# Weight-split schedule for the later head quads and first quad, and halved square accumulator on GpSimd

A Trainium2 kernel in raw Bass, reviewed for correctness before it was run.

## The reference

~~~python
import numpy as np
import jax
import jax.numpy as jnp
def _softmax(x, axis=-1):
    return jax.nn.softmax(x, axis=axis)
def _gelu(x):
    return jax.nn.gelu(x, approximate=True)
def _silu(x):
    return jax.nn.silu(x)
def _sigmoid(x):
    return jax.nn.sigmoid(x)
def _layernorm(x, axis=-1, eps=1e-05):
    m = jnp.mean(x, axis=axis, keepdims=True)
    v = jnp.var(x, axis=axis, keepdims=True)
    return (x - m) / jnp.sqrt(v + eps)
def _scatter_add(tgt, idx, src, axis=0):
    return tgt.at[idx].add(src)
def _segment_sum(src, seg, n):
    return jax.ops.segment_sum(src, seg, n)
kernel_name = 'mk_seq_postln_d1_jaxref_r8_9eb48a'
def setup_inputs(seed: int=0):
    np.random.seed(seed)
    _w = jnp.asarray
    def _L0_attn_setup():
        import jax, jax.numpy as jnp
        import numpy as np
        H = 32
        D = 64
        BS = 32
        LAYER_IDX = 0
        NUM_LAYERS = 32
        EPS = 1e-05
        def _decay_buffers():
            base = 1.0 / 2.0 ** (8.0 / H)
            rate = base ** (jnp.arange(H, dtype=jnp.float32) + 1.0)
            factor = 1.0 - LAYER_IDX / (NUM_LAYERS - 1 + 1e-05) + 1e-05
            slope = (rate * factor)[:, None, None]
            r = jnp.arange(BS, dtype=jnp.float32) + 1.0
            query_decay = jnp.exp(-slope * r[:, None])
            key_decay = jnp.exp(-slope * (BS - r[:, None]))
            dd = r[:, None] - r[None, :]
            dd = slope * dd[None, :, :]
            dd = jnp.where(dd >= 0, -dd, -jnp.inf)
            diagonal_decay = jnp.exp(dd)[None]
            block_decay = jnp.exp(-slope * BS)
            return (slope, query_decay, key_decay, diagonal_decay, block_decay)
        def _rmsnorm(x, w):
            v = jnp.mean(x.astype(jnp.float32) ** 2, axis=-1, keepdims=True)
            return (x * jax.lax.rsqrt(v + EPS)).astype(x.dtype) * w
        key = jax.random.key(seed)
        ks = jax.random.split(key, 4)
        b, s, hid = (2, 512, 256)
        return {'hidden_states': jax.random.normal(ks[0], (b, s, hid), jnp.float32), 'qkv_w': jax.random.normal(ks[1], (3 * H * D, hid), jnp.float32) * 0.02, 'out_w': jax.random.normal(ks[2], (hid, H * D), jnp.float32) * 0.02, 'gate_w': jax.random.normal(ks[3], (H * D, hid), jnp.float32) * 0.02, 'norm_w': jnp.ones((H * D,), jnp.float32)}
    _L0_attn_in = _L0_attn_setup()
    def _L0_ffn_setup():
        import jax, jax.numpy as jnp
        import numpy as np
        E, K, H, F = (64, 6, 256, 96)
        G, KG = (8, 4)
        SHARED_F = 96
        SCALE = 2.5
        T = 2 * 128
        CAP = 2 * (T * K // E)
        def _grouped_topk(logits, bias):
            scores = jax.nn.sigmoid(logits.astype(jnp.float32))
            scores_b = scores + bias[None, :]
            gs = scores_b.reshape(-1, G, E // G)
            group_scores = jnp.sum(jax.lax.top_k(gs, 2)[0], axis=-1)
            gidx = jax.lax.top_k(group_scores, KG)[1]
            rows = jnp.arange(group_scores.shape[0])[:, None]
            group_mask = jnp.zeros_like(group_scores).at[rows, gidx].set(1.0)
            score_mask = jnp.repeat(group_mask, E // G, axis=-1) > 0
            tmp = jnp.where(score_mask, scores_b, -jnp.inf)
            topk_ids = jax.lax.top_k(tmp, K)[1]
            topk_w = jnp.take_along_axis(scores, topk_ids, axis=-1)
            topk_w = topk_w / jnp.sum(topk_w, axis=-1, keepdims=True)
            return (topk_w * SCALE, topk_ids)
        def _routed_moe(x, topk_w, topk_ids, w_gate, w_up, w_down):
            Tn = x.shape[0]
            flat_e = topk_ids.reshape(-1)
            order = jnp.argsort(flat_e)
            se = flat_e[order]
            pos = jnp.arange(Tn * K) - jnp.searchsorted(se, se, side='left')
            tok = order // K
            valid = pos < CAP
            slot = jnp.where(valid, pos, CAP)
            buf = jnp.zeros((E, CAP + 1, H), x.dtype).at[se, slot].set(x[tok])[:, :CAP]
            h = jax.nn.silu(jnp.einsum('ech,ehf->ecf', buf, w_gate)) * jnp.einsum('ech,ehf->ecf', buf, w_up)
            out = jnp.einsum('ecf,efh->ech', h, w_down)
            gathered = out[se, jnp.minimum(pos, CAP - 1)] * valid.astype(x.dtype)[:, None]
            w = topk_w.reshape(-1)[order].astype(x.dtype)[:, None]
            return jax.ops.segment_sum(gathered * w, tok, num_segments=Tn)
        key = jax.random.key(seed)
        ks = jax.random.split(key, 9)
        s = 0.02
        return dict(hidden_states=jax.random.normal(ks[0], (2, 128, H), jnp.float32), gate_w=jax.random.normal(ks[1], (H, E), jnp.float32) * s, bias=jax.random.normal(ks[2], (E,), jnp.float32) * s, w_gate=jax.random.normal(ks[3], (E, H, F), jnp.float32) * s, w_up=jax.random.normal(ks[4], (E, H, F), jnp.float32) * s, w_down=jax.random.normal(ks[5], (E, F, H), jnp.float32) * s, ws_gate=jax.random.normal(ks[6], (H, SHARED_F), jnp.float32) * s, ws_up=jax.random.normal(ks[7], (H, SHARED_F), jnp.float32) * s, ws_down=jax.random.normal(ks[8], (SHARED_F, H), jnp.float32) * s)
    _L0_ffn_in = _L0_ffn_setup()
    _d = {'L0_attn_hidden_states': _L0_attn_in['hidden_states'], 'L0_attn_qkv_w': _L0_attn_in['qkv_w'], 'L0_attn_out_w': _L0_attn_in['out_w'], 'L0_attn_gate_w': _L0_attn_in['gate_w'], 'L0_attn_norm_w': _L0_attn_in['norm_w'], 'L0_ffn_gate_w': _L0_ffn_in['gate_w'], 'L0_ffn_bias': _L0_ffn_in['bias'], 'L0_ffn_w_gate': _L0_ffn_in['w_gate'], 'L0_ffn_w_up': _L0_ffn_in['w_up'], 'L0_ffn_w_down': _L0_ffn_in['w_down'], 'L0_ffn_ws_gate': _L0_ffn_in['ws_gate'], 'L0_ffn_ws_up': _L0_ffn_in['ws_up'], 'L0_ffn_ws_down': _L0_ffn_in['ws_down']}
    _x0 = _d['L0_attn_hidden_states']
    _d['L0_attn_hidden_states'] = jax.random.normal(jax.random.fold_in(jax.random.key(seed), 1), (16, 256, 256), dtype=_x0.dtype)
    del _x0
    return _d
def reference(L0_attn_hidden_states, L0_attn_qkv_w, L0_attn_out_w, L0_attn_gate_w, L0_attn_norm_w, L0_ffn_gate_w, L0_ffn_bias, L0_ffn_w_gate, L0_ffn_w_up, L0_ffn_w_down, L0_ffn_ws_gate, L0_ffn_ws_up, L0_ffn_ws_down):
    def _L0_attn_ref(hidden_states, qkv_w, out_w, gate_w, norm_w):
        import jax, jax.numpy as jnp
        import numpy as np
        H = 32
        D = 64
        BS = 32
        LAYER_IDX = 0
        NUM_LAYERS = 32
        EPS = 1e-05
        def _decay_buffers():
            base = 1.0 / 2.0 ** (8.0 / H)
            rate = base ** (jnp.arange(H, dtype=jnp.float32) + 1.0)
            factor = 1.0 - LAYER_IDX / (NUM_LAYERS - 1 + 1e-05) + 1e-05
            slope = (rate * factor)[:, None, None]
            r = jnp.arange(BS, dtype=jnp.float32) + 1.0
            query_decay = jnp.exp(-slope * r[:, None])
            key_decay = jnp.exp(-slope * (BS - r[:, None]))
            dd = r[:, None] - r[None, :]
            dd = slope * dd[None, :, :]
            dd = jnp.where(dd >= 0, -dd, -jnp.inf)
            diagonal_decay = jnp.exp(dd)[None]
            block_decay = jnp.exp(-slope * BS)
            return (slope, query_decay, key_decay, diagonal_decay, block_decay)
        def _rmsnorm(x, w):
            v = jnp.mean(x.astype(jnp.float32) ** 2, axis=-1, keepdims=True)
            return (x * jax.lax.rsqrt(v + EPS)).astype(x.dtype) * w
        b, s, hid = hidden_states.shape
        nb = s // BS
        _, qd, kd, dd, bd = _decay_buffers()
        qkv = jax.nn.silu(hidden_states @ qkv_w.T)
        qkv = qkv.reshape(b, s, H, 3 * D)
        q, k, v = jnp.split(qkv, 3, axis=-1)
        def to_blocks(t):
            return t.transpose(0, 2, 1, 3).reshape(b, H, nb, BS, D).transpose(2, 0, 1, 3, 4)
        qb, kb, vb = (to_blocks(q), to_blocks(k), to_blocks(v))
        qd_ = qd[None]
        kd_ = kd[None]
        bd_ = bd[None]
        def step(state, blk):
            qi, ki, vi = blk
            aw = jnp.einsum('bhid,bhjd->bhij', qi, ki) * dd
            intra = jnp.einsum('bhij,bhjd->bhid', aw, vi)
            inter = jnp.einsum('bhid,bhde->bhie', qi * qd_, state)
            new_state = state * bd_ + jnp.einsum('bhsd,bhse->bhde', ki * kd_, vi)
            return (new_state, intra + inter)
        state0 = jnp.zeros((b, H, D, D), hidden_states.dtype)
        _, ys = jax.lax.scan(step, state0, (qb, kb, vb))
        attn = ys.transpose(1, 2, 0, 3, 4).reshape(b, H, s, D)
        attn = attn.transpose(0, 2, 1, 3).reshape(b, s, H * D)
        attn = _rmsnorm(attn, norm_w)
        gate = jax.nn.sigmoid(hidden_states @ gate_w.T)
        return gate * attn @ out_w.T
    def _L0_ffn_ref(hidden_states, gate_w, bias, w_gate, w_up, w_down, ws_gate, ws_up, ws_down):
        import jax, jax.numpy as jnp
        import numpy as np
        E, K, H, F = (64, 6, 256, 96)
        G, KG = (8, 4)
        SHARED_F = 96
        SCALE = 2.5
        T = 2 * 128
        CAP = 2 * (T * K // E)
        def _grouped_topk(logits, bias):
            scores = jax.nn.sigmoid(logits.astype(jnp.float32))
            scores_b = scores + bias[None, :]
            gs = scores_b.reshape(-1, G, E // G)
            group_scores = jnp.sum(jax.lax.top_k(gs, 2)[0], axis=-1)
            gidx = jax.lax.top_k(group_scores, KG)[1]
            rows = jnp.arange(group_scores.shape[0])[:, None]
            group_mask = jnp.zeros_like(group_scores).at[rows, gidx].set(1.0)
            score_mask = jnp.repeat(group_mask, E // G, axis=-1) > 0
            tmp = jnp.where(score_mask, scores_b, -jnp.inf)
            topk_ids = jax.lax.top_k(tmp, K)[1]
            topk_w = jnp.take_along_axis(scores, topk_ids, axis=-1)
            topk_w = topk_w / jnp.sum(topk_w, axis=-1, keepdims=True)
            return (topk_w * SCALE, topk_ids)
        def _routed_moe(x, topk_w, topk_ids, w_gate, w_up, w_down):
            Tn = x.shape[0]
            flat_e = topk_ids.reshape(-1)
            order = jnp.argsort(flat_e)
            se = flat_e[order]
            pos = jnp.arange(Tn * K) - jnp.searchsorted(se, se, side='left')
            tok = order // K
            valid = pos < CAP
            slot = jnp.where(valid, pos, CAP)
            buf = jnp.zeros((E, CAP + 1, H), x.dtype).at[se, slot].set(x[tok])[:, :CAP]
            h = jax.nn.silu(jnp.einsum('ech,ehf->ecf', buf, w_gate)) * jnp.einsum('ech,ehf->ecf', buf, w_up)
            out = jnp.einsum('ecf,efh->ech', h, w_down)
            gathered = out[se, jnp.minimum(pos, CAP - 1)] * valid.astype(x.dtype)[:, None]
            w = topk_w.reshape(-1)[order].astype(x.dtype)[:, None]
            return jax.ops.segment_sum(gathered * w, tok, num_segments=Tn)
        orig_shape = hidden_states.shape
        x = hidden_states.reshape(-1, H)
        router_logits = x @ gate_w
        topk_w, topk_ids = _grouped_topk(router_logits, bias)
        y = _routed_moe(x, topk_w, topk_ids, w_gate, w_up, w_down)
        shared = jax.nn.silu(x @ ws_gate) * (x @ ws_up) @ ws_down
        return (y + shared).reshape(orig_shape)
    x = L0_attn_hidden_states
    x = _layernorm(x + _L0_attn_ref(x, L0_attn_qkv_w, L0_attn_out_w, L0_attn_gate_w, L0_attn_norm_w), axis=-1)
    x = _layernorm(x + _L0_ffn_ref(x, L0_ffn_gate_w, L0_ffn_bias, L0_ffn_w_gate, L0_ffn_w_up, L0_ffn_w_down, L0_ffn_ws_gate, L0_ffn_ws_up, L0_ffn_ws_down), axis=-1)
    return x
_drawn_inputs = setup_inputs
def setup_inputs(seed=0):
    import zlib
    import numpy as np
    out = dict(_drawn_inputs(seed))
    spreads = {'L0_attn_norm_w': (1.0, 0.2)}
    factors = {'L0_ffn_gate_w': 8.0,
     'L0_ffn_bias': 8.0,
     'L0_ffn_w_gate': 8.0,
     'L0_ffn_w_up': 8.0,
     'L0_ffn_w_down': 8.0,
     'L0_ffn_ws_gate': 5.553,
     'L0_ffn_ws_up': 5.493,
     'L0_ffn_ws_down': 5.476}
    for name, (base, spread) in spreads.items():
        noise = np.random.default_rng([zlib.crc32(name.encode()), seed]).standard_normal(out[name].shape)
        drawn = base * np.exp(spread * noise) if base else spread * noise
        out[name] = jnp.asarray(drawn.astype(out[name].dtype))
    for name, factor in factors.items():
        out[name] = (out[name] * factor).astype(out[name].dtype)
    return out
~~~

## The kernel before

This version passed the check below.

Parts that the change does not touch are left out, as marked.

~~~python
import concourse.bass as bass
from concourse import mybir
from contextlib import ExitStack
F32 = mybir.dt.float32
F16 = mybir.dt.float16
U32 = mybir.dt.uint32
ALU = mybir.AluOpType
ACT = mybir.ActivationFunctionType
P = 128
SEQS, T, HID = 16, 256, 256
TOK = SEQS * T
HEADS, HD = 32, 64
INNER = HEADS * HD
QH = 4
NQ = HEADS // QH
STEPS = SEQS * NQ
NT = T // P
NC = HID // P
QW, GW, OW = NC * 3 * 256, NC * 256, 2 * HID
PREP = QW + GW + OW
W_SCALE = 1024.0
EPS = 1e-5
EXP, TOPK, GROUPS, TOPG, FF = 64, 6, 8, 4, 96
CAP = 2 * ((2 * 128) * TOPK // EXP)
ROUTE_SCALE = 2.5
PAIRS = EXP // 2
ROW = HID + EXP
BANDS = 112
BAND = 64
NEG = -1e30
FAR = 8192.0
RING = 8
AHEAD = 6
OUTBUF = 4
PAIR_W = 2 * 2 * NC * FF + 2 * HID
FIN = 2
FINALS = TOK // P // FIN
FACT = 4
SH = 256
LN1_LINKS, ROUTE_LINKS, FIND_LINKS = 3, 14, 5
PARTS = 4
PART = NC * 256
EARLY = 3
def parts_split(quad, part):
    steps = PARTS + 1 if quad < EARLY else 2
    before = quad * (PARTS + 1) if quad < EARLY else EARLY * (PARTS + 1) + (quad - EARLY) * 2
    return before + (part + 1 if quad < EARLY else (1 if part < PARTS else steps))
def split_ranges(quad):
    return [(i * PART, (i + 1) * PART) for i in range(PARTS)] if quad < EARLY else [(0, PARTS * PART)]
def wait(eng, sem, value):
    if not (isinstance(value, int) and value <= 0):
        eng.wait_ge(sem, value)
def wait_apart(eng, passed, *waits):
    for sem, v in waits:
        wait(eng, sem, v)
    eng.sem_inc(passed, 1)
class Chain:
    def __init__(self, eng, sem, before, passed=None):
        self.eng, self.sem, self.before, self.n, self.passed = eng, sem, before, 0, passed
    def link(self, instruction):
        self.n += 1
        instruction.then_inc(self.sem, 1)
        if self.passed is None:
            self.eng.wait_ge(self.sem, self.before + self.n)
        else:
            wait_apart(self.eng, self.passed, (self.sem, self.before + self.n))
def block_kernel(nc, x, xT, wprep, normw, decay, eye, tri, w_router, bias2, w_shared, w_shared_down,
                 w_experts, w_down, slot_consts, out):
    grows = nc.dram_tensor("gather_rows", (TOK, ROW), F32, kind="Internal").ap()
    sums = nc.dram_tensor("sums", (2 * TOK + P, HID), F32, kind="Internal").ap()
# ... lines 71 to 74 left out
    with ExitStack() as ctx:
        def sb(name, shape, dt=F32):
            return ctx.enter_context(nc.sbuf_tensor(f"sb_{name}", shape, dt))
        def sem(name):
            return ctx.enter_context(nc.semaphore(name))
        W = sb("W", [P, 2 * NQ * (QW + GW)], F16)
# ... lines 81 to 83 left out
        D = sb("D", [P, NQ, QH * T])
        nw = sb("nw", [P, HEADS // 2])
        xs = sb("xs", [P, NC * T])
        xh = sb("xh", [P, 2 * NC * T], F16)
        xl = sb("xl", [P, 2 * NC * T], F16)
        xn = sb("xn", [P, NT, HID])
        q32 = sb("q32", [P, 2, T])
        k32 = sb("k32", [P, 2, T])
        q2h = [sb(f"q2h{i}", [P, 2, 2, T], F16) for i in range(2)]
        q2l = [sb(f"q2l{i}", [P, 2, 2, T], F16) for i in range(2)]
        k2 = [sb(f"k2{i}", [P, 2, 2, T], F16) for i in range(2)]
        khB = sb("khB", [P, 2, T], F16)
        v32 = [sb(f"v32{i}", [P, NT, QH * HD]) for i in range(2)]
        gt = [sb(f"gt{i}", [P, 2 * T]) for i in range(2)]
        S = sb("S", [P, QH, T + P])
        y32 = sb("y32", [P, 2 * T])
        yh = sb("yh", [P, 2 * T], F16)
        yl = sb("yl", [P, 2 * T], F16)
        sq = sb("sq", [P, 2 * T])
        acc = sb("acc", [P, 2 * T])
        o32 = sb("o32", [P, NT, HID])
        z = sb("z", [P, NT, HID])
        ssv = sb("ssv", [P, NT])
        rstd1 = sb("rstd1", [P, NT])
        mhalf = sb("mhalf", [P, FIN])
        st6 = sb("st6", [P, 2, FIN, 6])
        mv = sb("mv", [P, FIN, 2])
        vv = sb("vv", [P, FIN])
        rstd2 = sb("rstd2", [P, FIN])
        nmr = sb("nmr", [P, FACT, FIN])
        frs = sb("frs", [P, FACT, FIN])
        fmv = sb("fmv", [P, FACT, FIN, 2])
        xr = sb("xr", [P, NT, ROW])
        x1T = sb("x1T", [P, NC, T])
        wr = sb("wr", [P, NC, EXP])
        wsh = sb("wsh", [P, NC, 2 * FF])
        wsd = sb("wsd", [FF, HID])
        b2 = sb("b2", [P, NT, EXP])
# ... lines 122 to 179 left out
        CHUNK = FIN * HID
# ... lines 181 to 190 left out
        pQ, pK, pV, pG, pS0, pS1, pC, pO = [
            ctx.enter_context(nc.psum_tensor(n, [P, 512], F32))
# ... lines 193 to 199 left out
        s_mhalf = sem("s_mhalf")
        s_part = [sem(f"s_part{i}") for i in range(PARTS)]
        s_stage = [sem(f"s_stage{i}") for i in range(2)]
        s_decay = [sem(f"s_decay{i}") for i in range(NQ)]
        s_wh, s_wl = sem("s_wh"), sem("s_wl")
        s_xin = sem("s_xin")
        s_xh = sem("s_xh")
        s_x = sem("s_x")
        s_xn = sem("s_xn")
        s_q, s_k, s_v, s_g = sem("s_q"), sem("s_k"), sem("s_v"), sem("s_g")
        s_qe, s_ke, s_ve, s_ge = sem("s_qe"), sem("s_ke"), sem("s_ve"), sem("s_ge")
        s_ql = sem("s_ql")
        s_q2 = sem("s_q2")
        s_k2 = sem("s_k2")
        s_S = sem("s_S")
        s_Sm = sem("s_Sm")
        s_C = sem("s_C")
        s_y = sem("s_y")
        s_yh, s_yl = sem("s_yh"), sem("s_yl")
        s_sq = sem("s_sq")
        s_acc = sem("s_acc")
        s_D = sem("s_D")
        s_oe = sem("s_oe")
        s_ss, s_sse = sem("s_ss"), sem("s_sse")
        s_rstd1 = sem("s_rstd1")
        s_ln1 = sem("s_ln1")
        s_z = sem("s_z")
        s_var, s_rstd2 = sem("s_var"), sem("s_rstd2")
        s_x1 = sem("s_x1")
        s_T, s_x1T = sem("s_T"), sem("s_x1T")
        s_r, s_th = sem("s_r"), sem("s_th")
        s_route = sem("s_route")
        s_mask, s_w = sem("s_mask"), sem("s_w")
        s_tile = [sem(f"s_tile{i}") for i in range(RING)]
        s_sho = sem("s_sho")
        s_cum, s_cume = sem("s_cum"), sem("s_cume")
        s_find = sem("s_find")
        s_rows = sem("s_rows")
        s_zero = sem("s_zero")
# ... lines 239 to 252 left out
        HALF = [(0, 64), (64, 128)]
# ... lines 254 to 266 left out
        def _(sp):
            def load_weights(Q):
                if Q >= 2:
                    sp.wait_ge(s_wl, parts_split(Q - 2, PARTS))
                sp.dma_start(stage[:, Q % 2, :], wprep[Q]).then_inc(s_stage[Q % 2], 16)
            def load_decays(Q):
                sp.dma_start(D[:, Q, :], decay[Q]).then_inc(s_decay[Q], 16)
            sp.dma_start(xs[:, :].rearrange("p (c n) -> p c n", c=NC), xT_t[0]).then_inc(s_xin, 16)
            for i in range(PARTS):
                sp.dma_start(stage[:, 0, i * PART:(i + 1) * PART], wprep[0][:, i * PART:(i + 1) * PART]).then_inc(s_part[i], 16)
            sp.dma_start(nw[:, :], normw).then_inc(s_nwin, 16)
            sp.dma_start(stage[:, 0, PARTS * PART:PREP], wprep[0][:, PARTS * PART:PREP]).then_inc(s_stage[0], 16)
            load_weights(1)
            load_decays(0)
# ... lines 281 to 328 left out
            with sp.Fori(0, PAIRS // RING - 1) as i:
                for r in range(RING):
                    before = RING * i + r
                    sp.wait_ge(s_md, before + 1)
                    load_pair(before + RING, r)
                    sp.wait_ge(s_sho, before + 1)
                    load_tile(before + RING, r)
            parts = [a.rearrange("(c k p) n -> c p k n", p=P, k=FIN) for a in (sums[0:TOK, :], sums[TOK:2 * TOK, :], out)]
# ... lines 337 to 346 left out
        def _(pe):
            def group(dst, terms, **kw):
                for i, (a, m) in enumerate(terms):
                    last = nc.tensor.matmul(dst, a, m, start=(i == 0), stop=(i == len(terms) - 1), **kw)
                return last
            PASSES = [(0, 0), (1, 0), (0, 1)]
            def tokens(b, part, c, t0, n):
                at = (b % 2) * (NC * T) + (c * T + t0)
                return (xh, xl)[part][:, bass.ds(at, n)]
            def weights(part, q, col, n):
                return Wv[:, part, q, col:col + n]
            def transposed(b, q, bank, cols):
# ... lines 359 to 362 left out
                return last
            def weights_split(b, q, part):
                if isinstance(b, int) and b == 0:
                    pe.wait_ge(s_wl, parts_split(q, part))
            def project_q(b, q, g):
                weights_split(b, q, 0)
                if q == 0:
                    pe.wait_ge(s_x, b + 1)
                wait(pe, s_qe, g)
                transposed(b, q, pQ, lambda c: c * 256).then_inc(s_q, 1)
            def project_k(b, q, g):
                weights_split(b, q, 1)
                wait(pe, s_ke, g)
                transposed(b, q, pK, lambda c: PART + c * 256).then_inc(s_k, 1)
            def project_v(b, q, g):
                weights_split(b, q, 2)
                wait(pe, s_ve, g)
                for t in range(NT):
                    last = group(pV[:, t * T:(t + 1) * T],
# ... lines 382 to 384 left out
            def project_gate(b, q, g):
                weights_split(b, q, 3)
                wait(pe, s_ge, g)
                transposed(b, q, pG, lambda c: 3 * PART + c * 256).then_inc(s_g, 1)
            def scores(q, h, u):
                if u == 0:
                    pe.wait_ge(s_q2, h + 1)
                    pe.wait_ge(s_k2, h + 1)
                    wait(pe, s_Sm, 2 * h)
                else:
                    pe.wait_ge(s_Sm, 2 * h + 1)
# ... lines 396 to 402 left out
            def attention(q, h):
                pe.wait_ge(s_Sm, 2 * h + 2)
                pe.wait_ge(s_ve, h + 1)
                wait(pe, s_sq, h)
                i = q % 2
                for u in range(2):
                    for t in range(NT):
                        for e in range(2):
                            head = 2 * u + e
                            last = nc.tensor.matmul(pC[64 * e:64 * e + 64, u * T + t * P:(u + 1) * T],
                                                    v32[i][:, t, head * HD:(head + 1) * HD],
                                                    S[:, head, 0:T] if t == 0 else S[:, head, T:T + P],
                                                    start=(t == 0), stop=(t == NT - 1))
                last.then_inc(s_C, 1)
            def output(b, q, h):
                pe.wait_ge(s_yl, h + 1)
                if q == 0:
                    wait(pe, s_oe, b)
                for u in range(2):
                    for t in range(NT):
                        for n, (w, y) in enumerate(PASSES):
                            last = nc.tensor.matmul(
                                pO[:, t * HID:(t + 1) * HID], (yh, yl)[y][:, u * T + t * P:u * T + (t + 1) * P],
                                Wo[:, w, q, u * HID:(u + 1) * HID], start=(q == 0 and u == 0 and t == 0 and n == 0),
                                stop=(q == NQ - 1 and u == 1 and n == 2), skip_group_check=True)
                last.then_inc(s_D, 1)
            def piece(b, q, h):
                if q in (1, 2, 3, 5):
                    wait(pe, s_sq, h)
                if q == 1:
                    pe.wait_ge(s_acc, 8 * b)
                    for t in range(NT):
                        last = group(pC[:, t:t + 1], [(acc[:, u * T + t * P:u * T + (t + 1) * P], ones[:, 0:1]) for u in range(2)])
                    last.then_inc(s_ss, 1)
                if q == 2:
                    pe.wait_ge(s_x1, b)
                    for t in range(NT):
                        for c in range(NC):
                            last = nc.tensor.transpose(pC[:, c * T + t * P:c * T + (t + 1) * P],
                                                       xr[:, t, c * P:(c + 1) * P], ident[:, :])
                    last.then_inc(s_T, 1)
                if q == 3:
                    pe.wait_ge(s_x1T, b)
                    for t in range(NT):
                        last = group(pC[:, t * EXP:(t + 1) * EXP],
                                     [(x1T[:, c, t * P:(t + 1) * P], wr[:, c, :]) for c in range(NC)])
                    last.then_inc(s_r, 1)
                if q == 5:
                    pe.wait_ge(s_mask, b)
                    nc.tensor.matmul(pC[0:EXP, 0:T], mask[:, 0, :], triu[:, 0:T], start=True, stop=False)
                    nc.tensor.matmul(pC[0:EXP, P:T], mask[:, 1, :], triu[:, 0:P], start=False, stop=True).then_inc(s_cum, 1)
            def bank_of_attention(b, q):
                done = {2: s_sse, 3: s_x1T, 4: s_th, 6: s_cume}.get(q)
# ... lines 456 to 487 left out
            def transpose_tokens(p, r):
                pe.wait_ge(s_tile[r], 16 * (p // RING + 1) if isinstance(p, int) else p * 2 + (16 - 2 * r))
                pe.wait_ge(s_gath[r], 16 * (p // RING + 1) if isinstance(p, int) else p * 2 + (16 - 2 * r))
                wait(pe, s_xgT, p - 1)
                for c in range(NC):
                    nc.tensor.transpose(pT[r % 2][:, SH + c * P:SH + (c + 1) * P], x1s[:, r, c * P:(c + 1) * P], ident[:, :])
# ... lines 494 to 497 left out
            def gate_up(p, r):
                pe.wait_ge(s_xgT, p + 1)
                pe.wait_ge(s_ring[r], 32 * (p // RING + 1) if isinstance(p, int) else p * 4 + (32 - 4 * r))
                wait(pe, s_mh, p - 1)
                for c in range(NC):
                    for e in range(2):
# ... lines 504 to 509 left out
            def transpose_inner(p, r):
                pe.wait_ge(s_mh, p + 1)
                wait(pe, s_mhT, p - 1)
                nc.tensor.transpose(pHT[r % 2][0:FF, 0:BANDS], mh[:, r % 2, :], ident[0:BANDS, 0:BANDS]).then_inc(s_mht, 1)
            def down(p, r):
                pe.wait_ge(s_mhT, p + 1)
                wait(pe, s_sho, p - 1)
                nc.tensor.matmul(pDn[r % 2][:, SH:SH + HID], sh[:, r % OUTBUF, :], wsd[:, :], start=True, stop=True)
                for e in range(2):
# ... lines 519 to 544 left out
        def _(act):
            def split_weights(Q, parts=range(PARTS + 1)):
                i = Q % 2
                if Q > 0 and 0 in parts:
                    act.wait_ge(s_stage[i], 16 * (Q // 2 + 1))
                for n, (a, z_) in enumerate(split_ranges(Q)):
                    if n not in parts:
                        continue
                    if Q == 0:
                        act.wait_ge(s_part[n], 16)
                    nc.scalar.activation(Wv[:, 0, Q, a:z_], stage[:, i, a:z_], ACT.Copy, scale=W_SCALE).then_inc(s_wh, 1)
                if PARTS not in parts:
                    return
                if Q == 0:
                    act.wait_ge(s_stage[i], 16)
                    act.wait_ge(s_nw, 1)
                for u in range(2):
                    a = QW + GW + u * HID
                    last = nc.scalar.activation(Wo[:, 0, Q, u * HID:(u + 1) * HID], stage[:, i, a:a + HID],
                                                ACT.Copy, scale=nw[:, 2 * Q + u:2 * Q + u + 1])
                last.then_inc(s_wh, 1)
            def act_q(q, g):
                act.wait_ge(s_q, g + 1)
                wait(act, s_q2, g)
                wait(act, s_S, 2 * (g - 1))
                nc.scalar.activation(q32[:, :, :], pQ[:, :].rearrange("p (u n) -> p u n", u=2), ACT.Silu, scale=1 / W_SCALE)
                for e, (a, z_) in enumerate(HALF):
# ... lines 572 to 575 left out
            def act_k(q, g):
                act.wait_ge(s_k, g + 1)
                wait(act, s_k2, g)
                a, b_ = [pK[lo:hi, :].rearrange("p (u n) -> p u n", u=2) for lo, hi in HALF]
                nc.scalar.activation(k32[:, :, :], pK[:, :].rearrange("p (u n) -> p u n", u=2), ACT.Silu, scale=1 / W_SCALE)
                nc.scalar.activation(k2[q % 2][0:64, :, 0, :], a, ACT.Silu, scale=1 / W_SCALE)
                nc.scalar.activation(k2[q % 2][0:64, :, 1, :], b_, ACT.Silu, scale=1 / W_SCALE)
                nc.scalar.activation(khB[64:128, :, :], b_, ACT.Silu, scale=1 / W_SCALE).then_inc(s_ke, 1)
            def act_v(q, g):
                act.wait_ge(s_v, g + 1)
                wait(act, s_C, g - 1)
                nc.scalar.activation(v32[q % 2][:, :, :].rearrange("p t n -> p (t n)"), pV[:, :], ACT.Silu,
                                     scale=1 / W_SCALE).then_inc(s_ve, 1)
            def act_gate(q, g):
                act.wait_ge(s_g, g + 1)
                wait(act, s_y, g - 1)
                nc.scalar.activation(gt[q % 2][:, :], pG[:, :], ACT.Tanh, scale=0.5 / W_SCALE).then_inc(s_ge, 1)
            def act_y(h):
                act.wait_ge(s_y, h + 1)
                wait(act, s_D, h)
                nc.scalar.activation(yh[:, :], y32[:, :], ACT.Copy).then_inc(s_yh, 1)
                wait(act, s_acc, h)
                nc.scalar.activation(sq[:, :], pC[:, :], ACT.Square).then_inc(s_sq, 1)
            def piece(b, q):
                if q == 3:
                    act.wait_ge(s_T, b)
                    nc.scalar.activation(x1T[:, :, :].rearrange("p c n -> p (c n)"), pC[:, :], ACT.Copy).then_inc(s_x1T, 1)
                if q == 4:
                    act.wait_ge(s_r, b)
                    nc.scalar.activation(th[:, :, :].rearrange("p t n -> p (t n)"), pC[:, 0:NT * EXP], ACT.Tanh,
                                         scale=0.5).then_inc(s_th, 1)
            def step(b, q):
                g = b * NQ + q
                if behind(b):
                    piece(b, q)
                early = isinstance(b, int) and b == 0 and q + 1 < EARLY
                if isinstance(b, int) and b == 0 and EARLY <= q + 1 < NQ:
                    split_weights(q + 1)
                if has(g):
                    act_q(q, g)
                if early:
                    split_weights(q + 1, (0, 1))
                if has(g - 2):
                    act_y(g - 2)
                if has(g):
# ... lines 621 to 626 left out
                    act_gate(q, g)
            act.wait_ge(s_xin, 16)
            nc.scalar.activation(xh[:, 0:NC * T], xs[:, :], ACT.Copy).then_inc(s_xh, 1)
            split_weights(0)
            sequences(act, step)
            def evacuate(p, r):
                act.wait_ge(s_mT, p + 1)
                wait(act, s_mgu, p - 1)
                bank = pT[r % 2][:, :].rearrange("p (s c n) -> p s c n", s=2, c=NC)
                nc.scalar.activation(xgT[:, r % 2, :, :], bank[:, 0, :, 0:BANDS], ACT.Copy)
                nc.scalar.activation(sxT[:, r % 2, :, :], bank[:, 1, :, :], ACT.Copy).then_inc(s_xgT, 1)
            def pairs(i):
                for r in range(RING):
                    p = RING * i + r
                    if not (isinstance(p, int) and p == PAIRS - 1):
                        evacuate(p + 1, (r + 1) % RING)
                    act.wait_ge(s_mgu, p + 1)
                    wait(act, s_mh, p - 1)
                    nc.scalar.activation(mhs[:, r % 2, :], pH[r % 2][0:BANDS, 0:FF], ACT.Silu)
                    nc.scalar.activation(shs[:, r % 2, :], pH[r % 2][0:FF, SH:SH + P], ACT.Silu).then_inc(s_mhs, 1)
                    if not (isinstance(p, int) and p < 1):
                        evacuate_inner(p - 1, (r - 1) % RING)
            def evacuate_inner(p, r):
                act.wait_ge(s_mht, p + 1)
                wait(act, s_md, p - 1)
                nc.scalar.activation(mhT[:, r % 2, :], pHT[r % 2][0:FF, 0:BANDS], ACT.Copy).then_inc(s_mhT, 1)
            evacuate(0, 0)
            pairs(0)
            with act.Fori(1, PAIRS // RING - 1) as i:
                pairs(i)
            pairs(PAIRS // RING - 1)
            evacuate_inner(PAIRS - 1, RING - 1)
            for c in range(FINALS):
                act.wait_ge(s_nm, c + 1)
                for k in range(FIN):
                    last = nc.scalar.activation(fo[c][:, k, :], f0[c][:, k, :], ACT.Identity,
                                                scale=frs[:, c % FACT, k:k + 1], bias=nmr[:, c % FACT, k:k + 1])
                last.then_inc(s_fo, 1)
        @block.vector
        def _(dve):
            def split_weights(Q, parts=range(PARTS + 1)):
                i = Q % 2
                for n, (a, z_) in enumerate(split_ranges(Q)):
                    if n not in parts:
                        continue
                    dve.wait_ge(s_wh, parts_split(Q, n))
                    nc.vector.scalar_tensor_tensor(Wv[:, 1, Q, a:z_], stage[:, i, a:z_], W_SCALE, Wv[:, 0, Q, a:z_],
                                                   ALU.mult, ALU.subtract).then_inc(s_wl, 1)
                if PARTS not in parts:
                    return
                dve.wait_ge(s_wh, parts_split(Q, PARTS))
                for u in range(2):
                    a = QW + GW + u * HID
                    cols = slice(u * HID, (u + 1) * HID)
                    last = nc.vector.scalar_tensor_tensor(Wo[:, 1, Q, cols], stage[:, i, a:a + HID],
                                                          nw[:, 2 * Q + u:2 * Q + u + 1], Wo[:, 0, Q, cols],
                                                          ALU.mult, ALU.subtract)
                last.then_inc(s_wl, 1)
            def gate(q, h):
                dve.wait_ge(s_C, h + 1)
                dve.wait_ge(s_ge, h + 1)
                nc.vector.scalar_tensor_tensor(y32[:, :], gt[q % 2][:, :], 1.0, pC[:, :], ALU.add, ALU.mult).then_inc(s_y, 1)
            def low_y(h):
                dve.wait_ge(s_yh, h + 1)
# ... lines 691 to 712 left out
            def norm_sums(b):
                f = (2 * W_SCALE) ** 2
                dve.wait_ge(s_ss, b)
                nc.vector.tensor_scalar(ssv[:, :], pC[:, 0:NT], f / INNER, f * EPS, ALU.mult, ALU.add).then_inc(s_sse, 1)
            def residual(b):
                chain = Chain(dve, s_ln1, LN1_LINKS * (b - 1), s_dve_passed)
# ... lines 719 to 793 left out
            def running_counts(b):
                dve.wait_ge(s_cum, b)
                nc.vector.tensor_scalar(cumb[:, 0:T], pC[0:EXP, 0:T], carry[:, 0:1], None, ALU.add).then_inc(s_cume, 1)
            def search(b):
                wait_apart(dve, s_dve_passed, (s_cume, b))
# ... lines 799 to 809 left out
            def step(b, q):
# ... lines 811 to 815 left out
                    nc.vector.tensor_copy(cumb[:, T:T + CAP], vals[:, :])
                if behind(b):
                    if q == 2:
                        norm_sums(b)
                        evacuate_output(b)
                        residual(b)
                    if q == 4:
                        route_scores(b)
                    if q == 5:
                        route_groups(b)
                        route_experts(b)
                    if q == 6:
                        running_counts(b)
                        search(b)
                    if q == 7:
                        fill_slots(b)
                        route_weights(b)
                early = isinstance(b, int) and b == 0 and q + 1 < EARLY
                if isinstance(b, int) and b == 0 and EARLY <= q + 1 < NQ:
                    split_weights(q + 1)
                if has(g - 2):
                    gate((q - 2) % NQ, g - 2)
                if has(g - 1) and early:
                    decayed(b, (q - 1) % NQ, g - 1, 0)
                if has(g):
                    low_q(q, g)
                if early:
                    split_weights(q + 1, (0, 1))
                if has(g - 2):
                    low_y(g - 2)
                if behind(b) and q == 2:
                    normed(b)
                if has(g - 1) and not early:
                    decayed(b, (q - 1) % NQ, g - 1, 0)
                if early:
                    split_weights(q + 1, (2,))
                if has(g):
                    low_k(q, g)
                if has(g - 1):
                    decayed(b, (q - 1) % NQ, g - 1, 1)
                if early:
                    split_weights(q + 1, (3, PARTS))
                if isinstance(b, int) and b == 0 and q == NQ - 1:
                    dve.wait_ge(s_decay[q], 16)
                if isinstance(b, int) and b == SEQS and q == 1:
                    nc.vector.memset(wo, 0.0)
            nc.vector.memset(zeros[:, :], 0.0).then_inc(s_init, 1)
            nc.vector.memset(z[:, :, :], 0.0).then_inc(s_z, 1)
            for a, value in ((ones[:, :], 1.0), (gs[:, :, :], NEG), (carry[:, :], 0.0), (first[:, :], 0.0),
                             (ids[:, :], 4 * FAR)):
                nc.vector.memset(a, value)
            dve.wait_ge(s_xh, 1)
            nc.vector.tensor_tensor(xl[:, 0:NC * T], xs[:, :], xh[:, 0:NC * T], ALU.subtract).then_inc(s_x, 1)
            dve.wait_ge(s_nwin, 16)
            nc.vector.tensor_scalar(nw[:, :], nw[:, :], W_SCALE, None, ALU.mult).then_inc(s_nw, 1)
            split_weights(0)
            sequences(dve, step)
            chain = Chain(dve, s_slots, 0)
            nc.vector.scalar_tensor_tensor(idss[:, :], ids[:, :], region, dummy, ALU.add, ALU.min)
            chain.link(nc.vector.tensor_scalar(idsg[:, :], ids[:, :], float(TOK - 1), None, ALU.min))
            for dst, src in ((bandg, idsg), (bands, idss)):
                for e, (a, z_) in enumerate(((0, BAND), (BAND, BANDS))):
                    last = nc.vector.tensor_scalar(dst[:, a:z_], src[:, 0:z_ - a], pick[:, e:e + 1], None, ALU.mult)
            last.then_inc(s_ids, 1)
            dve.wait_ge(s_idp, 1)
            nc.vector.tensor_copy(gidx[:, :], pC[0:BANDS, 0:PAIRS])
            nc.vector.tensor_copy(sidx[:, :], pO[0:BANDS, 0:PAIRS]).then_inc(s_idx, 1)
            dve.wait_ge(s_idx, 1)
            def gather_column(p, r):
                nc.vector.tensor_copy(gcol[:, r:r + 1], gidx[:, bass.ds(p, 1)]).then_inc(s_gcol, 1)
            def weigh(p, r):
                dve.wait_ge(s_md, p + 1)
                wait(dve, s_sc, 16 * (p + 1 - OUTBUF))
                for e in range(2):
                    a = BAND * e
# ... lines 891 to 893 left out
                nc.vector.tensor_tensor(shared[:, bass.ds(p, 1), :].rearrange("p o n -> p (o n)"), pDn[r % 2][:, SH:SH + HID],
                                        x1s[:, r, :], ALU.add).then_inc(s_sho, 1)
            def pairs(i):
                for r in range(RING):
                    p = RING * i + r
                    dve.wait_ge(s_mhs, p + 1)
                    wait(dve, s_mht, p - 1)
                    wait(dve, s_md, p + 1 - OUTBUF)
                    nc.vector.tensor_tensor(sh[:, r % OUTBUF, :], shs[:, r % 2, :], pH[r % 2][0:FF, SH + P:SH + 2 * P], ALU.mult)
                    nc.vector.tensor_tensor(mh[:, r % 2, :], mhs[:, r % 2, :], pH[r % 2][0:BANDS, FF:2 * FF],
# ... lines 904 to 917 left out
            for c in range(FINALS + 2):
                if c < FINALS:
                    dve.wait_ge(s_fl[c], 32)
                    nc.vector.tensor_tensor(f0[c], f0[c], f1[c], ALU.add).then_inc(s_fadd, 1)
                if 1 <= c <= FINALS:
                    i = c - 1
# ... lines 924 to 929 left out
                if c < FINALS:
                    dve.wait_ge(s_fadd, 2 * c + 1)
                    nc.vector.tensor_tensor(f0[c], f0[c], fo[c], ALU.add).then_inc(s_fadd, 1)
                if 1 <= c <= FINALS:
                    dve.wait_ge(s_fag, c)
                    if c >= 2:
                        dve.wait_ge(s_frs, c - 1)
                    nc.vector.tensor_scalar(vv[:, :], fmv[:, (c - 1) % FACT, :, 1], EPS, None, ALU.add).then_inc(s_fv, 1)
                if c >= 2:
                    i = (c - 2) % FACT
                    dve.wait_ge(s_frs, c - 1)
                    nc.vector.scalar_tensor_tensor(nmr[:, i, :], fmv[:, i, :, 0], -1.0, frs[:, i, :],
                                                   ALU.mult, ALU.mult).then_inc(s_nm, 1)
                if c < FINALS:
                    dve.wait_ge(s_fadd, 2 * c + 2)
                    for k in range(FIN):
                        last = nc.vector.bn_stats(st6[:, c % 2, k, :], f0[c][:, k, :])
                    last.then_inc(s_fst, 1)
        @block.gpsimd
        def _(pool):
            def split_tokens(b):
                at = (b % 2) * (NC * T)
                waits = [(s_xin, 16 * (b + 1))]
                if not (isinstance(b, int) and b < 2):
                    waits.append((s_g, NQ * (b - 1)))
                wait_apart(pool, s_pool_passed, *waits)
                nc.gpsimd.tensor_copy(xh[:, bass.ds(at, NC * T)], xs[:, :]).then_inc(s_xh, 1)
                pool.wait_ge(s_xh, b + 1)
                nc.gpsimd.tensor_tensor(xl[:, bass.ds(at, NC * T)], xs[:, :], xh[:, bass.ds(at, NC * T)], ALU.subtract).then_inc(s_x, 1)
            def add_squares(b, q, h):
                if q == 0:
                    wait_apart(pool, s_pool_passed, (s_sq, h + 1), (s_ss, b))
                    nc.gpsimd.tensor_copy(acc[:, :], sq[:, :]).then_inc(s_acc, 1)
                else:
                    pool.wait_ge(s_sq, h + 1)
                    pool.wait_ge(s_acc, h)
                    nc.gpsimd.tensor_tensor(acc[:, :], acc[:, :], sq[:, :], ALU.add).then_inc(s_acc, 1)
            def step(b, q):
                g = b * NQ + q
                last_b = isinstance(b, int) and b == SEQS
                if behind(b) and q == 2:
                    pool.wait_ge(s_sse, b)
                    nc.gpsimd.tensor_tensor(rstd1[:, :], ssv[:, :], mhalf[:, 0:NT], ALU.pow).then_inc(s_rstd1, 1)
                    pool.wait_ge(s_var, b)
                    nc.gpsimd.tensor_tensor(rstd2[:, 0:NT], vv[:, 0:NT], mhalf[:, 0:NT], ALU.pow).then_inc(s_rstd2, 1)
                if has(g - 2):
                    add_squares(b, (q - 2) % NQ, g - 2)
                if q == 3 and not last_b:
                    split_tokens(b + 1)
            nc.gpsimd.memset(mhalf[:, :], -0.5).then_inc(s_mhalf, 1)
            nc.gpsimd.iota(vals[:, :], [[1, CAP]], base=1, channel_multiplier=0, allow_small_or_imprecise_dtypes=True).then_inc(s_mhalf, 1)
            sequences(pool, step)
            def gather(p, r):
                wait_apart(pool, s_pool_passed, (s_gcol, p + 1), (s_wo, p + 1 - RING))
                nc.gpsimd.indirect_dma_start(xg[:, r, :], None, grows[:, :],
                                             bass.IndirectOffsetOnAxis(ap=gcol[:, r:r + 1], axis=0)).then_inc(s_gath[r], 16)
            def pairs(i):
                for r in range(RING):
                    p = RING * i + r
                    if not (isinstance(p, int) and p + AHEAD >= PAIRS):
                        gather(p + AHEAD, (r + AHEAD) % RING)
                    wait_apart(pool, s_pool_passed, (s_wo, p + 1), (s_sc, 16 * p))
                    nc.gpsimd.indirect_dma_start(sums[:, :], bass.IndirectOffsetOnAxis(ap=scol[:, r:r + 1], axis=0),
                                                 wo[:, r % OUTBUF, :], None, compute_op=ALU.add).then_inc(s_sc, 16)
            pool.wait_ge(s_rows, 16 * (SEQS + 1))
            for p in range(AHEAD):
                gather(p, p)
            pool.wait_ge(s_zero, 32)
            pairs(0)
            with pool.Fori(1, PAIRS // RING - 1) as i:
                pairs(i)
            pairs(PAIRS // RING - 1)
            for c in range(FINALS):
                pool.wait_ge(s_fv, c + 1)
                nc.gpsimd.tensor_tensor(frs[:, c % FACT, :], vv[:, :], mhalf[:, :], ALU.pow).then_inc(s_frs, 1)
def kernel(**inputs):
    import numpy as np
# ... lines 1007 to 1043 left out
    aps = {k: nc.dram_tensor(k, v.shape, mybir.dt.from_np(v.dtype), kind="ExternalInput").ap() for k, v in arrays.items()}
    out = nc.dram_tensor("out", (TOK, HID), F32, kind="ExternalOutput").ap()
# ... lines 1046 to 1049 left out
~~~

## The change

The change smooths the first sequence's start-up. The later quads' weight splits are cut into two halves and placed between the VectorE attention steps, and quad 0's four projection parts are split before VectorE waits for the norm weight. On GpSimd, the two column halves of the squares are first added into `fold`. The accumulator `acc` therefore shrinks to `[P, T]`, ScalarE can reuse `sq` as soon as the fold is done, and the norm sum needs one matmul per token tile instead of two.

~~~diff
--- before.py
+++ after.py
@@ -40,14 +40,14 @@
 LN1_LINKS, ROUTE_LINKS, FIND_LINKS = 3, 14, 5
 PARTS = 4
 PART = NC * 256
 EARLY = 3
+def split_ranges(quad):
+    n = PARTS if quad < EARLY else 2
+    return [(i * (PARTS * PART // n), (i + 1) * (PARTS * PART // n)) for i in range(n)]
 def parts_split(quad, part):
-    steps = PARTS + 1 if quad < EARLY else 2
-    before = quad * (PARTS + 1) if quad < EARLY else EARLY * (PARTS + 1) + (quad - EARLY) * 2
-    return before + (part + 1 if quad < EARLY else (1 if part < PARTS else steps))
-def split_ranges(quad):
-    return [(i * PART, (i + 1) * PART) for i in range(PARTS)] if quad < EARLY else [(0, PARTS * PART)]
+    before = sum(len(split_ranges(i)) + 1 for i in range(quad))
+    return before + part * len(split_ranges(quad)) // PARTS + 1
 def wait(eng, sem, value):
     if not (isinstance(value, int) and value <= 0):
         eng.wait_ge(sem, value)
 def wait_apart(eng, passed, *waits):
@@ -99,9 +99,10 @@
         y32 = sb("y32", [P, 2 * T])
         yh = sb("yh", [P, 2 * T], F16)
         yl = sb("yl", [P, 2 * T], F16)
         sq = sb("sq", [P, 2 * T])
-        acc = sb("acc", [P, 2 * T])
+        fold = sb("fold", [P, T])
+        acc = sb("acc", [P, T])
         o32 = sb("o32", [P, NT, HID])
         z = sb("z", [P, NT, HID])
         ssv = sb("ssv", [P, NT])
         rstd1 = sb("rstd1", [P, NT])
@@ -216,9 +217,9 @@
         s_C = sem("s_C")
         s_y = sem("s_y")
         s_yh, s_yl = sem("s_yh"), sem("s_yl")
         s_sq = sem("s_sq")
-        s_acc = sem("s_acc")
+        s_fold, s_acc = sem("s_fold"), sem("s_acc")
         s_D = sem("s_D")
         s_oe = sem("s_oe")
         s_ss, s_sse = sem("s_ss"), sem("s_sse")
         s_rstd1 = sem("s_rstd1")
@@ -431,9 +432,9 @@
                     wait(pe, s_sq, h)
                 if q == 1:
                     pe.wait_ge(s_acc, 8 * b)
                     for t in range(NT):
-                        last = group(pC[:, t:t + 1], [(acc[:, u * T + t * P:u * T + (t + 1) * P], ones[:, 0:1]) for u in range(2)])
+                        last = group(pC[:, t:t + 1], [(acc[:, t * P:(t + 1) * P], ones[:, 0:1])])
                     last.then_inc(s_ss, 1)
                 if q == 2:
                     pe.wait_ge(s_x1, b)
                     for t in range(NT):
@@ -593,9 +594,9 @@
             def act_y(h):
                 act.wait_ge(s_y, h + 1)
                 wait(act, s_D, h)
                 nc.scalar.activation(yh[:, :], y32[:, :], ACT.Copy).then_inc(s_yh, 1)
-                wait(act, s_acc, h)
+                wait(act, s_fold, h)
                 nc.scalar.activation(sq[:, :], pC[:, :], ACT.Square).then_inc(s_sq, 1)
             def piece(b, q):
                 if q == 3:
                     act.wait_ge(s_T, b)
@@ -668,9 +669,9 @@
                 i = Q % 2
                 for n, (a, z_) in enumerate(split_ranges(Q)):
                     if n not in parts:
                         continue
-                    dve.wait_ge(s_wh, parts_split(Q, n))
+                    dve.wait_ge(s_wh, parts_split(Q, 0) + n)
                     nc.vector.scalar_tensor_tensor(Wv[:, 1, Q, a:z_], stage[:, i, a:z_], W_SCALE, Wv[:, 0, Q, a:z_],
                                                    ALU.mult, ALU.subtract).then_inc(s_wl, 1)
                 if PARTS not in parts:
                     return
@@ -830,10 +831,9 @@
                     if q == 7:
                         fill_slots(b)
                         route_weights(b)
                 early = isinstance(b, int) and b == 0 and q + 1 < EARLY
-                if isinstance(b, int) and b == 0 and EARLY <= q + 1 < NQ:
-                    split_weights(q + 1)
+                later = isinstance(b, int) and b == 0 and EARLY <= q + 1 < NQ
                 if has(g - 2):
                     gate((q - 2) % NQ, g - 2)
                 if has(g - 1) and early:
                     decayed(b, (q - 1) % NQ, g - 1, 0)
@@ -844,8 +844,10 @@
                 if has(g - 2):
                     low_y(g - 2)
                 if behind(b) and q == 2:
                     normed(b)
+                if later:
+                    split_weights(q + 1, (0,))
                 if has(g - 1) and not early:
                     decayed(b, (q - 1) % NQ, g - 1, 0)
                 if early:
                     split_weights(q + 1, (2,))
@@ -854,8 +856,10 @@
                 if has(g - 1):
                     decayed(b, (q - 1) % NQ, g - 1, 1)
                 if early:
                     split_weights(q + 1, (3, PARTS))
+                if later:
+                    split_weights(q + 1, (1, PARTS))
                 if isinstance(b, int) and b == 0 and q == NQ - 1:
                     dve.wait_ge(s_decay[q], 16)
                 if isinstance(b, int) and b == SEQS and q == 1:
                     nc.vector.memset(wo, 0.0)
@@ -865,11 +869,12 @@
                              (ids[:, :], 4 * FAR)):
                 nc.vector.memset(a, value)
             dve.wait_ge(s_xh, 1)
             nc.vector.tensor_tensor(xl[:, 0:NC * T], xs[:, :], xh[:, 0:NC * T], ALU.subtract).then_inc(s_x, 1)
+            split_weights(0, range(PARTS))
             dve.wait_ge(s_nwin, 16)
             nc.vector.tensor_scalar(nw[:, :], nw[:, :], W_SCALE, None, ALU.mult).then_inc(s_nw, 1)
-            split_weights(0)
+            split_weights(0, (PARTS,))
             sequences(dve, step)
             chain = Chain(dve, s_slots, 0)
             nc.vector.scalar_tensor_tensor(idss[:, :], ids[:, :], region, dummy, ALU.add, ALU.min)
             chain.link(nc.vector.tensor_scalar(idsg[:, :], ids[:, :], float(TOK - 1), None, ALU.min))
@@ -956,15 +961,17 @@
                 nc.gpsimd.tensor_copy(xh[:, bass.ds(at, NC * T)], xs[:, :]).then_inc(s_xh, 1)
                 pool.wait_ge(s_xh, b + 1)
                 nc.gpsimd.tensor_tensor(xl[:, bass.ds(at, NC * T)], xs[:, :], xh[:, bass.ds(at, NC * T)], ALU.subtract).then_inc(s_x, 1)
             def add_squares(b, q, h):
+                pool.wait_ge(s_sq, h + 1)
+                wait(pool, s_acc, h)
+                nc.gpsimd.tensor_tensor(fold[:, :], sq[:, 0:T], sq[:, T:2 * T], ALU.add).then_inc(s_fold, 1)
                 if q == 0:
-                    wait_apart(pool, s_pool_passed, (s_sq, h + 1), (s_ss, b))
-                    nc.gpsimd.tensor_copy(acc[:, :], sq[:, :]).then_inc(s_acc, 1)
+                    wait_apart(pool, s_pool_passed, (s_fold, h + 1), (s_ss, b))
+                    nc.gpsimd.tensor_copy(acc[:, :], fold[:, :]).then_inc(s_acc, 1)
                 else:
-                    pool.wait_ge(s_sq, h + 1)
-                    pool.wait_ge(s_acc, h)
-                    nc.gpsimd.tensor_tensor(acc[:, :], acc[:, :], sq[:, :], ALU.add).then_inc(s_acc, 1)
+                    pool.wait_ge(s_fold, h + 1)
+                    nc.gpsimd.tensor_tensor(acc[:, :], acc[:, :], fold[:, :], ALU.add).then_inc(s_acc, 1)
             def step(b, q):
                 g = b * NQ + q
                 last_b = isinstance(b, int) and b == SEQS
                 if behind(b) and q == 2:
~~~

## The check

The check is the build for the chip, then a run in the instruction-level simulator with its race detector on. The run must end, and the outputs must be finite and agree with the reference within bounds. The ways it can end:

A. it passes
B. a data race: two accesses to the same memory (SBUF, PSUM or DRAM) that nothing orders, a PSUM bank conflict among them
C. a semaphore race: a wait that different increments can meet, or an increment or clear that is not ordered with a wait and can change what the wait sees
D. deadlock or hang: instructions wait on each other for ever, whether the build finds the cycle, the simulator stops, or the run times out
E. NaN or inf turns up in an output or on the way
F. wrong values: finite, but they differ from the reference by more than the check allows
G. a read of memory that was never written or still holds another tile's data, or an access out of bounds
H. the build refuses the kernel: no space, an operand or instruction that the hardware rules do not allow, or a check of the builder such as low-precision accumulation
I. the chip stops the program with an error

## The review, before the run

**Split counts.** `split_ranges` gives 4 ranges of 512 columns for quads 0–2 and 2 ranges of 1024 for quads 3–7.
- ScalarE increments `s_wh` once per range and once for the output weights: 5 per early quad, 3 per later quad.
- `parts_split(3, part)` has `before` = 15 and returns 16, 16, 17, 17, 18 for parts 0 to 4.
- The columns are q, k, v, gate at 512 each, so range 0 holds q and k, and range 1 holds v and gate. PE's `weights_split(b, q, 2)` waits for 17, which is the second half.
- VectorE's `parts_split(Q, 0) + n` gives 16 and 17 for quad 3, then 18 for the output weights.
- `(0,)` returns before the output weights and `(1, PARTS)` finishes them, so `s_wl` also advances by 3.

**Stage reuse.** `load_weights(Q)` waits for `parts_split(Q - 2, PARTS)`, the last `s_wl` increment of that quad. VectorE has by then waited for ScalarE's last `s_wh`, so both readers of `stage` are done.

**Output weights without their own PE wait.** For quad 7, PE waits only for `before + 2`, while `Wo` is `before + 3`. `output` also waits `s_yl >= h + 1`. `low_y(7)` follows the end of VectorE step 6, where the split now sits, so the order holds.

**Norm weight at the start.** VectorE needs `s_wh` 1–4, which ScalarE gives after `s_part` alone. VectorE then scales `nw` and raises `s_nw`, ScalarE passes and raises `s_wh` to 5, and VectorE reads `nw`. There is no cycle, and the read of `nw` is ordered through ScalarE.

**Deadlock from later placement.** The split of quad q+1 now ends after `decayed(..., 1)` of step q.
- Its inputs come from ScalarE's split at the start of step q. That split needs the load gated by the split of quad q−1, which finished in VectorE step q−2.
- The work ahead of it in step q (`gate`, `low_q`, `low_y`, `low_k`, `decayed`) concerns g−2, g−1 and g, and none of it needs quad q+1's weights.
- The early quads already place `(3, PARTS)` at the same spot.
- This would break only if hidden PE code projected quad q+1 before finishing step q's scores, or if hidden SP code loaded decays several weight loads late. The calls shown make both unlikely.

**`sq`.** ScalarE writes it and GpSimd reads it after `s_sq >= h + 1`. ScalarE's rewrite waits `s_fold >= h`, so folds 0..h−1 are finished. The fold is now the only reader, so dropping `s_acc` here is sound.

**`fold` and `acc`.** The Trainium skill's GPSIMD Engine Reference says consecutive Pool instructions are not a barrier between the cores, so explicit waits matter.
- `wait(pool, s_acc, h)` protects `fold` from being overwritten and covers the read of old `acc`.
- `s_fold >= h + 1` orders the read of `fold`.
- At q = 0, `(s_ss, b)` keeps the copy behind PE's last read of `acc`.
- PE's `s_acc >= 8 * b` still holds, with one increment per h. `s_fold` is also one per h, 128 in all, and the integer h = 0 case skips the waits for `h`.

**Norm sums.** Each `pC[:, t:t+1]` is now a single matmul with start and stop. The Trainium skill's PSUM page says a start clears bits and not data, so the second column does not disturb the first. Both head halves are already summed in `fold`, and the slices end at 256, the width of `acc`. Only fp32 addition order changes; a routing tie could flip, but that is remote.

**Space and build.** `fold` plus `acc` equals the old `acc` in bytes. One semaphore is added. The register-valued waits have the same form as the ones they replace.

**Least trust.** The VectorE position of `split_weights(q + 1, (1, PARTS))` against the SP and PE step order that is not shown; after that, any hidden use of `acc` at its old width.

Chances: A 87%, B 3%, C 1%, D 4%, E 0.5%, F 2%, G 1%, H 1%, I 0.5%.

Forecast: A

## The result

The version passed the check.

## Which parts matter

Each of these was run through the same check:

- the change without its part at lines 435 to 597 (from `last = group(pC[:, t:t + 1], [(acc[:, u * T + t * P:u * T + (t + 1) * `) of the kernel before: was refused by the build ("IndexError: slice (Some(256), Some(384), None) for dimension 1 is out of range [0, 256] for [128, 256] /   line 484, in _: sequences(pe, step) /   line 262, in sequences: step(b, q)")
- the change without its part at lines 869 to 966 (from `dve.wait_ge(s_nwin, 16)`) of the kernel before: was refused by the build ("AssertionError: tensor_copy free size mismatch: AP[0] has 256 elements per partition, AP[1] has 512 elements per partition /   line 985, in _: sequences(pool, step) /   line 259, in sequences: step(0, q)")

## Why

The check passed, so the orderings below hold in the simulator with its race detector. The part-out runs pin only the shapes. Nothing isolates the individual waits.

**Width of `acc`.** The new `acc` has 256 columns. Two runs show that the new declaration, the PE reads and the GpSimd writes must change together.
- With the PE lines left as they were, the slice `u * T + t * P` reaches 256 at `u = 1`, `t = 0`. The build refused `slice (Some(256), Some(384), None)`.
- With the GpSimd lines left as they were, `tensor_copy(acc[:, :], sq[:, :])` pairs 256 elements with 512, and the build refused that.

Both runs also reverted something else: the `s_fold` wait on ScalarE in the first, and the start-up order on VectorE in the second. The build stopped before either could be tested.

**`sq`, `fold` and `acc`.**
- Step `h` of GpSimd folds after `pool.wait_ge(s_sq, h + 1)`, so `sq` is complete.
- `wait(pool, s_acc, h)` means that the previous accumulation has finished reading `fold` and writing `acc`.
- `s_fold >= h + 1` then stands before `fold` is read.
- At the first quad, `(s_ss, b)` holds the overwrite of `acc` until PE has read the previous sums.
- ScalarE rewrites `sq` after `wait(act, s_fold, h)`. The fold is the only reader of `sq` in the printed code, so this suffices. The old wait on `s_acc` would also have been safe, only later, because each `s_acc` increment follows its fold.
- Dropping `wait(pool, s_acc, h)` would let a fold overwrite `fold` with no wait on the accumulation still reading it (not run).

**Split counts.** ScalarE raises `s_wh` by 3 for each later quad. For quad 3 the values are 16, 17 and 18. `parts_split` takes a part, as before (projections 0 to 3, and 4 for the output weights), while VectorE's loop counts ranges, which are now 0 and 1 for a later quad. The line `parts_split(Q, 0) + n` converts between the two and gives 16 and 17. The unchanged `parts_split(Q, n)` would have given 16 for both, so VectorE's `s_wh` wait before range 1 of `Wv` would not by itself cover ScalarE's write of that range (not run). PE asks by part and gets 16, 16, 17, 17, which matches q and k in range 0 and v and gate in range 1. The stage reload waits for 18, the last increment of quad 3.

**Start-up.** In ScalarE's order, ranges 0 to 3 raise `s_wh` to 4, then `act.wait_ge(s_nw, 1)` stands before the increment to 5. VectorE splits `range(PARTS)`, which needs only 1 to 4, then scales `nw` and raises `s_nw`, and only then takes `(PARTS,)`, which needs 5. Had the whole `split_weights(0)` moved ahead of the scaling, VectorE's wait for 5 would stand before its increment of `s_nw`. ScalarE's wait on `s_nw` would stand before its increment to 5, so neither could move (not run).

**Later placement.** VectorE finishes the split of quad q+1 at the end of step q. The reload that feeds it depends on the split of quad q−1, finished in step q−2. The work ahead of it in step q uses quads already split. `Wo` has no PE wait of its own for the last quad, but `output` waits for `s_yl`, and `low_y` for a quad runs two steps after that quad's step, well behind its split.

**Norm sums.** One matmul per token tile over the folded squares gives the same sum as two over the halves; only the fp32 addition order changes.

**Not settled.** The PE and SP step orders sit in lines that are left out; the pass covers them, but no run shows the margin. No time was printed, so the gain is unknown.

## On a chip

The simulator pass leaves open whether the new order is faster on a chip: the Trainium skill's page "SBUF — State Buffer" says a VectorE instruction with two SBUF inputs and a GpSimd instruction that reads SBUF exclude each other, and the weight splits and the fold are such a pair. The fold, the copy and the add each work within a partition, so no GpSimd core reads what another core wrote; the explicit semaphore waits in the code order them as well. No chip run is shown.

## The review in hindsight

The forecast was right, and the deciding steps were counts done with real numbers. The review worked out "`parts_split(3, part)` has `before` = 15 and returns 16, 16, 17, 17, 18" and set that against VectorE's `parts_split(Q, 0) + n`, which closes the place where two meanings of an index meet. It also placed the `s_nw` wait between the fourth and fifth `s_wh` increments, which rules out the start-up cycle.

For `fold` it named one wait for each hazard: the overwrite, the read of `fold`, and PE's last read of `acc`. The remaining doubts, the PE and SP order and any other use of `acc`, lay in lines that are left out, and they were marked as such. The part-out runs bear out that the old uses of `acc` no longer fit its new width. One step leans on a rule that does not reach this code: the missing barrier between GpSimd cores concerns reads of partitions that another core wrote, and the fold, copy and add stay within a partition. The waits it listed are in the code all the same, so the forecast is not affected.

## What to carry to other kernels

When a buffer is narrowed, check every slice and copy against the new width: both part-out runs were refused for exactly that. When the number of steps behind a count function changes, recompute each caller's value with numbers, because a caller that counts ranges and one that counts parts need different waits. When a wait moves to an earlier semaphore, list every reader of the buffer and see that the earlier increment comes after the last of them. A part-out run that the build refuses says nothing about the ordering of the other lines bundled with it.
